# Gated cross-attention convolution block with ternary-weight quantised gated feed-forward

A Trainium2 kernel in raw Bass, and a series of changes to it. Each change is traced through the code, then its result is given.

The kernel runs five engine programs ordered only by semaphores. Tensor transposes the inputs and convolves pairwise key products with Toeplitz taps for 16 heads in each of two batch halves. Vector multiplies the results by the queries into `prod`, Pool halves the addends, and `mix` with `residual` forms `x1`. The feed-forward part turns the weights into signs with a scale, quantises the normalised `x1`, and runs `gate_up`, `hidden`, `turn_hidden` and `down` for eight batches. PSUM banks and dead SBUF regions are reused throughout: `tr`, `acc` and the three `conv` banks change roles, and `kk[:, 0]` later holds `ln2`, `xq` and `xqT`.

## The inputs

The reference program's inputs, by name, type and shape:

~~~text
x: float32 [8, 128, 256]
ctx_2048: float32 [8, 128, 256]
g_xattn: float32 [1]
g_ffn: float32 [1]
L0_xattn_ssm_kernel: float32 [16, 256]
L0_xattn_D: float32 [16]
L0_ffn_w_gate: float32 [1024, 256]
L0_ffn_w_up: float32 [1024, 256]
L0_ffn_w_down: float32 [256, 1024]
~~~

## The kernel

This version passes the check below.

~~~python
from contextlib import ExitStack
import concourse.bass as bass
from concourse import mybir
ALU = mybir.AluOpType
ACT = mybir.ActivationFunctionType
F32 = mybir.dt.float32
BF16 = mybir.dt.bfloat16
AX_X = mybir.AxisListType.X
LN_EPS = 1e-5
Q_EPS = 1e-5
ROUND = 12582912.0
P = 128
HD = 8
HB = HD // 2
PAIRS = 3 * HB * HB
GH = 4
def gated_block(nc, x, ctx_in, g_xattn, g_ffn, filt, D, w_gate, w_up, w_down, out):
    B, S, L = x.shape
    H = filt.shape[0]
    F = w_gate.shape[0]
    NH = 2
    BH = B // NH
    NP = B // 2
    LB = L // P
    KT = L // P
    FT = F // P
    NG = H // GH
    ROWS = LB * BH
    SLOTS = HD
    ACC = SLOTS // 4
    FW = 512
    NF = F // FW
    assert S == P and L == 2 * P and B == 8 and H * HD == P and F == 2 * FW
    with ExitStack() as ctx:
        def sb(name, shape, dt=F32):
            return ctx.enter_context(nc.sbuf_tensor(name, shape, dt))
        def ps(name, shape):
            return ctx.enter_context(nc.psum_tensor(name, shape, F32))
        def sem(name):
            return ctx.enter_context(nc.semaphore(name))
        x_sb = sb("x_sb", [P, B, L])
        ident = sb("ident", [P, P])
        flip = sb("flip", [P, P])
        identb = sb("identb", [P, P], BF16)
        skip = sb("skip", [H, 1])
        toep = sb("toep", [P, H, L])
        kT = sb("kT", [P, NH, NG, ROWS, GH, HD])
        qT = sb("qT", [P, NH, ROWS, H, HD])
        kk = sb("kk", [P, NH, NG, ROWS, GH, PAIRS])
        prod = sb("prod", [P, NH, SLOTS, ROWS, P])
        late = prod[:, 1].rearrange("p s r n -> p (s r n)")
        WN = F * L // P
        xn = late[:, WN:2 * WN].rearrange("p (b l) -> p b l", b=B)
        ctx_sb = sb("ctx_sb", [P, B, L])
        wint = [kT[:, 0].rearrange("p g r h i -> p (g r h i)").bitcast(BF16), sb("wint1", [P, WN], BF16)[:],
                sb("wint2", [P, WN], BF16)[:]]
        wgT = sb("wgT", [P, KT, F], BF16)
        wuT = sb("wuT", [P, KT, F], BF16)
        wdT = sb("wdT", [P, FT, L], BF16)
        x1 = ctx_sb
        ones = sb("ones", [P, P])
        free = kk[:, 0].rearrange("p g r h c -> p (g r h c)")
        ln2 = free[:, 0:B * L].rearrange("p (b l) -> p b l", b=B)
        xq = free[:, B * L:B * L * 3 // 2].bitcast(BF16).rearrange("p (b l) -> p b l", b=B)
        xqT = free[:, B * L * 3 // 2:2 * B * L].bitcast(BF16).rearrange("p (b k t) -> p b k t", b=B, k=KT)
        sig = sb("sig", [P, 2, FW])
        ffn = sb("ffn", [P, 2 * WN])
        hid = [ffn[:, 0:F], ffn[:, F:2 * F], free[:, 2 * B * L:2 * B * L + F], free[:, 2 * B * L + F:2 * B * L + 2 * F]]
        hq = ffn[:, 2 * F:3 * F].bitcast(BF16).rearrange("p (n f) -> p n f", n=2)
        hqT = ffn[:, 3 * F:4 * F].bitcast(BF16).rearrange("p (n f t) -> p n f t", n=2, t=P)
        wraw = [late[:, 0:WN], ffn[:, 0:WN], ffn[:, WN:2 * WN]]
        sigf = sig[:].rearrange("p n c -> p (n c)")
        filt_sb = sigf[0:H, 0:L]
        taps = sigf[0:H, L:2 * L + P]
        junk = sigf.bitcast(BF16)
        y_sb = x_sb
        gains = sb("gains", [P, 2])
        tg = sb("tg", [P, 2])
        warm = sb("warm", [P, 1])
        stats = sb("stats", [P, B, 6])
        mv = sb("mv", [P, B, 2])
        rstd = sb("rstd", [P, B])
        veps = sb("veps", [P, B])
        neghalf = sb("neghalf", [P, B])
        stats2 = sb("stats2", [P, B, 6])
        mv2 = sb("mv2", [P, B, 2])
        rstd2 = sb("rstd2", [P, B])
        veps2 = sb("veps2", [P, B])
        negmean = sb("negmean", [P, BH])
        wabs = sb("wabs", [P, 3])
        wscale = sb("wscale", [P, 3])
        winv = sb("winv", [P, 3])
        dscale = sb("dscale", [P, 1])
        roundc = sb("roundc", [P, 1])
        unround = sb("unround", [P, 1])
        amax = sb("amax", [P, B])
        xs = sb("xs", [P, B])
        xinv = sb("xinv", [P, B])
        xrec = sb("xrec", [P, B])
        gs = sb("gs", [P, B])
        us = sb("us", [P, B])
        hm = sb("hm", [P, B])
        hs = sb("hs", [P, B])
        xam = sb("xam", [P, B])
        hrec = sb("hrec", [P, B])
        hinv = sb("hinv", [P, B])
        os_ = sb("os_", [P, B])
        taps_dram = nc.dram_tensor("taps_dram", (H, P + L), F32, kind="Internal").ap()
        conv = ps("conv", [P, 3, 512])
        gate = ps("gate", [P, 512])
        up = ps("up", [P, 2, 512])
        tr = ps("tr", [P, 512])
        acc = ps("acc", [P, 512])
        early = [gate[:], up[:, 0, :], up[:, 1, :], acc[:]]
        turned = [b.bitcast(BF16) for b in early[0:3]]
        s_ctx = [sem(f"ctx_loaded{i}") for i in range(NH)]
        s_x = [sem(f"x_loaded{i}") for i in range(NH)]
        s_taps = sem("taps_loaded")
        s_skip = sem("skip_loaded")
        s_tapsz = sem("taps_cleared")
        s_tapsd = sem("taps_added")
        s_tapsw = sem("taps_written")
        s_toep = [sem(f"toep_loaded{i}") for i in range(NG)]
        s_g = sem("gains_loaded")
        s_w = [sem(f"w_loaded{i}") for i in range(3)]
        s_const = sem("constants_set")
        s_ident = sem("ident_set")
        s_tg = sem("tanh_done")
        s_st = sem("ln1_stats")
        s_mv = sem("ln1_meanvar")
        s_rs = sem("ln1_rstd")
        s_vp = sem("ln1_veps")
        s_xn = sem("ln1_done")
        s_early = sem("early_transposed")
        s_earlyc = sem("early_copied")
        s_kk0 = sem("first_pairs_formed")
        s_kk = sem("pairs_formed")
        s_conv = sem("head_convolved")
        s_prod = sem("head_products")
        s_add1 = sem("addends_halved_once")
        s_add = sem("addends_halved")
        s_wabs = sem("w_abs_summed")
        s_wsum = sem("w_abs_total")
        s_wsc = sem("w_scales")
        s_dsc = sem("down_scale")
        s_wround = sem("w_rounded")
        s_wT = sem("w_turned")
        s_wTc = sem("w_turned_copied")
        s_wint = sem("w_integers")
        s_mix = sem("pair_mixed")
        s_x1 = sem("residual_done")
        s_mv2 = sem("ln2_meanvar")
        s_ln2 = sem("x_scale_chain")
        s_gs = sem("gate_scale_done")
        s_nm = sem("negated_mean")
        s_center = sem("x1_centred")
        s_xinv = sem("x_inverse_scale")
        s_lnr = sem("x_rounded")
        s_vp2 = sem("ln2_veps")
        s_rs2 = sem("ln2_rstd")
        s_xq = sem("x_quantised")
        s_xqp = sem("xq_transposed")
        s_xqT = sem("xq_copied")
        s_gate = sem("gate_done")
        s_up = sem("up_done")
        s_sig = sem("sigmoid_done")
        s_hid = sem("hidden_done")
        s_hch = sem("hidden_scale_chain")
        s_os = sem("out_scale_done")
        s_hr = sem("hidden_rounded")
        s_hq = sem("hidden_quantised")
        s_hp = sem("hidden_transposed")
        s_hT = sem("hidden_copied")
        s_y = sem("ffn_done")
        s_scaled = sem("out_scaled")
        s_fin1 = sem("first_finals_done")
        s_fin = sem("final_done")
        s_out = sem("out_stored")
        block = ctx.enter_context(nc.Block())
        WSUM_AT = {0: 6, 1: 9, 2: 14}
        TURN_W_AT = {0: -1, 1: 1, 2: 5}
        DVE_PAIRS = {(0, 0): 1, (0, 2): 2, (1, 0): 3}
        POOL_PAIRS = {(0, 1): 1, (0, 3): 2, (1, 1): 3, (1, 2): 4, (1, 3): 5}
        MIX_AT = 2
        XQ_AT = 12
        GU_AT = {14: (0, 0), 15: (0, 1)}
        @block.sync
        def _(sp):
            def load_half(dst, src, s, done):
                sp.dma_start(dst[:, s * BH:(s + 1) * BH, :],
                             src[s * BH:(s + 1) * BH].rearrange("b p l -> p b l")).then_inc(done, 16)
            sp.dma_start(filt_sb, filt).then_inc(s_taps, 16)
            load_half(ctx_sb, ctx_in, 0, s_ctx[0])
            load_half(x_sb, x, 0, s_x[0])
            sp.wait_ge(s_tapsd, 2)
            sp.dma_start(taps_dram, taps).then_inc(s_tapsw, 16)
            load_half(ctx_sb, ctx_in, 1, s_ctx[1])
            sp.wait_ge(s_tapsw, 16)
            def load_toep(g):
                sp.dma_start(toep[:, g * GH:(g + 1) * GH], bass.AP(
                    taps_dram.tensor, g * GH * (P + L), [[1, P], [P + L, GH], [1, L]])).then_inc(s_toep[g], 16)
            def load_weight(i, w):
                sp.dma_start(wraw[i].rearrange("p (t d) -> p t d", d=w.shape[1]),
                             w.rearrange("(t p) d -> p t d", p=P)).then_inc(s_w[i], 16)
            load_toep(0)
            load_half(x_sb, x, 1, s_x[1])
            load_toep(1)
            load_weight(0, w_gate)
            load_toep(2)
            load_weight(1, w_up)
            load_toep(3)
            load_weight(2, w_down)
            for t in range(B):
                if t < BH:
                    sp.wait_ge(s_fin1, t + 1)
                else:
                    sp.wait_ge(s_fin, t + 1 - BH)
                sp.dma_start(out[t], y_sb[:, t, :]).then_inc(s_out, 16)
            sp.wait_ge(s_out, 16 * B)
        def hidden_bank(t):
            return (tr[:] if t < BH or t % 2 == 0 else conv[:, 0, :]).bitcast(BF16)
        def xq_bank(n):
            return (tr[:], conv[:, 2, :], tr[:])[n].bitcast(BF16)
        def out_bank(t):
            return (acc[:] if t < BH or t % 2 == 0 else conv[:, 1, :])[:, 0:L]
        def gate_bank(n):
            return gate[:] if n < NF * BH or n % 2 == 0 else conv[:, 2, :]
        def mix_bank(p):
            return (acc[:], tr[:], conv[:, 0, :], conv[:, 1, :])[p]
        def form_pairs(eng, s, g):
            kg = kT[:, s, g].rearrange("p r h i -> p (r h) i")
            og = kk[:, s, g].rearrange("p r h c -> p (r h) c")
            n = ROWS * GH
            for blk, i0, j0 in ((0, 0, 0), (1, HB, HB), (2, 0, HB)):
                o = og[:, :, blk * HB * HB:(blk + 1) * HB * HB].rearrange("p n (i j) -> p n i j", i=HB)
                a = kg[:, :, i0:i0 + HB].unsqueeze(3).to_broadcast([P, n, HB, HB])
                b = kg[:, :, j0:j0 + HB].unsqueeze(2).to_broadcast([P, n, HB, HB])
                last = eng.tensor_tensor(o, a, b, ALU.mult)
            return last
        @block.gpsimd
        def _(pool):
            pool.dma_start(skip[:], D.unsqueeze(1)).then_inc(s_skip, 16)
            nc.gpsimd.memset(ident[:], 0.0).then_inc(s_const, 1)
            nc.gpsimd.memset(identb[:], 0.0).then_inc(s_const, 1)
            nc.gpsimd.memset(flip[:], 0.0).then_inc(s_const, 1)
            pool.wait_ge(s_const, 3)
            nc.gpsimd.affine_select(out=ident[:], in_=ident[:], compare_op=ALU.not_equal, fill=1.0,
                                    base=0, pattern=[[-1, P]], channel_multiplier=1).then_inc(s_ident, 1)
            nc.gpsimd.affine_select(out=identb[:], in_=identb[:], compare_op=ALU.not_equal, fill=1.0,
                                    base=0, pattern=[[-1, P]], channel_multiplier=1).then_inc(s_ident, 1)
            nc.gpsimd.affine_select(out=flip[:], in_=flip[:], compare_op=ALU.not_equal, fill=1.0,
                                    base=1 - P, pattern=[[1, P]], channel_multiplier=1).then_inc(s_ident, 1)
            pool.dma_start(gains[:, 0:1], g_xattn.unsqueeze(0).to_broadcast([P, 1])).then_inc(s_g, 16)
            pool.dma_start(gains[:, 1:2], g_ffn.unsqueeze(0).to_broadcast([P, 1])).then_inc(s_g, 16)
            nc.gpsimd.memset(neghalf[:], -0.5).then_inc(s_const, 1)
            nc.gpsimd.memset(ones[:], 1.0).then_inc(s_const, 1)
            pool.wait_ge(s_const, 5)
            def rstd_of_half(s):
                pool.wait_ge(s_vp, s + 1)
                half = slice(s * BH, (s + 1) * BH)
                nc.gpsimd.tensor_tensor(rstd[:, half], veps[:, half], neghalf[:, half], ALU.pow).then_inc(s_rs, 1)
            def pairs(s, g):
                form_pairs(nc.gpsimd, s, g).then_inc(s_kk, 1)
            halved = [0]
            def halve(s, h0, n=GH):
                pool.wait_ge(s_prod, s * H + h0 + n)
                c = slice(h0 * HD, (h0 + n) * HD)
                lo = prod[:, s, 0:4, :, c].rearrange("p s r (h a j) -> p (s r) h a j", a=2, j=HB)
                hi = prod[:, s, 4:8, :, c].rearrange("p s r (h a j) -> p (s r) h a j", a=2, j=HB)
                for a in range(2):
                    nc.gpsimd.tensor_tensor(lo[:, :, :, a], lo[:, :, :, a], hi[:, :, :, 1 - a], ALU.add).then_inc(s_add1, 1)
                halved[0] += 1
                pool.wait_ge(s_add1, 2 * halved[0])
                nc.gpsimd.tensor_tensor(prod[:, s, 0:2, :, c], prod[:, s, 0:2, :, c], prod[:, s, 2:4, :, c],
                                        ALU.add).then_inc(s_add, 1)
            def rstd_of(n, b0, nb):
                pool.wait_ge(s_vp2, n + 1)
                nc.gpsimd.tensor_tensor(rstd2[:, b0:b0 + nb], veps2[:, b0:b0 + nb], neghalf[:, 0:nb],
                                        ALU.pow).then_inc(s_rs2, 1)
            def integers(t):
                pool.wait_ge(s_hr, t + 1)
                if t >= 2:
                    pool.wait_ge(s_hp, t - 1)
                nc.gpsimd.tensor_scalar(hq[:, t % 2, :], hid[t % 4], -ROUND, 1.0, ALU.add,
                                        ALU.mult).then_inc(s_hq, 1)
            def add_residual(t):
                pool.wait_ge(s_scaled, t + 1)
                nc.gpsimd.tensor_tensor(y_sb[:, t], y_sb[:, t], x1[:, t], ALU.add).then_inc(s_fin1, 1)
            rstd_of_half(0)
            pool.wait_ge(s_earlyc, 2)
            pairs(0, 1)
            pairs(0, 3)
            rstd_of_half(1)
            pool.wait_ge(s_earlyc, 4)
            pairs(1, 1)
            halve(0, 0)
            halve(0, 4)
            halve(0, 8)
            halve(0, 12, 2)
            halve(0, 14, 2)
            pairs(1, 2)
            pairs(1, 3)
            rstd_of(0, 0, 4)
            halve(1, 0)
            halve(1, 4)
            halve(1, 8)
            halve(1, 12, 2)
            halve(1, 14, 2)
            integers(0)
            rstd_of(1, 4, 2)
            rstd_of(2, 6, 2)
            integers(1)
            integers(2)
            add_residual(0)
            add_residual(1)
            integers(3)
            add_residual(2)
            integers(4)
            add_residual(3)
            for t in range(5, B):
                integers(t)
        @block.scalar
        def _(act):
            def copy_k(n, s, lb):
                act.wait_ge(s_early, n + 1)
                nc.scalar.copy(kT[:, s, :, lb * BH:(lb + 1) * BH].rearrange("p g b h i -> p b g (h i)"),
                               early[n % 4].rearrange("p (b g c) -> p b g c", b=BH, g=NG)).then_inc(s_earlyc, 1)
            def copy_q(n, s, lb):
                act.wait_ge(s_early, n + 1)
                nc.scalar.copy(qT[:, s, lb * BH:(lb + 1) * BH].rearrange("p b h i -> p (b h i)"),
                               early[n % 4]).then_inc(s_earlyc, 1)
            def sum_abs(i):
                act.wait_ge(s_w[i], 16)
                if i:
                    act.wait_ge(s_wabs, i)
                else:
                    act.wait_ge(s_tapsw, 16)
                nc.scalar.activation(junk, wraw[i], ACT.Abs, accum_out=wabs[:, i:i + 1]).then_inc(s_wabs, 1)
            def round_weight(i):
                act.wait_ge(s_wsc, 2 * (i + 1))
                nc.scalar.activation(wraw[i], wraw[i], ACT.Identity, bias=roundc[:],
                                     scale=winv[:, i:i + 1]).then_inc(s_wround, 1)
            def sign_weight(i):
                act.wait_ge(s_wround, i + 1)
                if i == 0:
                    act.wait_ge(s_kk, NG // 2)
                    act.wait_ge(s_kk0, NG // 2)
                nc.scalar.activation(wint[i], wraw[i], ACT.Sign, bias=unround[:]).then_inc(s_wint, 1)
            def copy_weight(i):
                for c in range(2):
                    n = 2 * i + c
                    act.wait_ge(s_wT, n + 1)
                    dst = (wgT, wuT)[i][:, c, :] if i < 2 else \
                        wdT[:, c * 4:(c + 1) * 4, :].rearrange("p f o -> p (f o)")
                    nc.scalar.copy(dst, turned[n % 3]).then_inc(s_wTc, 1)
            act.wait_ge(s_tapsz, 3)
            nc.scalar.activation(warm[:], roundc[:], ACT.Sigmoid)
            for lb in range(LB):
                copy_k(lb, 0, lb)
            for lb in range(LB):
                copy_k(2 + lb, 1, lb)
            act.wait_ge(s_g, 32)
            nc.scalar.activation(tg[:], gains[:], ACT.Tanh).then_inc(s_tg, 1)
            act.wait_ge(s_tapsz, 3)
            for lb in range(LB):
                copy_q(4 + lb, 0, lb)
            sum_abs(0)
            for lb in range(LB):
                copy_q(6 + lb, 1, lb)
            sum_abs(1)
            round_weight(0)
            sign_weight(0)
            sum_abs(2)
            round_weight(1)
            sign_weight(1)
            copy_weight(0)
            round_weight(2)
            sign_weight(2)
            copy_weight(1)
            copy_weight(2)
            act.wait_ge(s_nm, 1)
            for b in range(BH):
                nc.scalar.activation(ln2[:, b], x1[:, b], ACT.Identity, bias=negmean[:, b:b + 1]).then_inc(s_center, 1)
            act.wait_ge(s_xinv, 1)
            for b in range(BH):
                nc.scalar.activation(ln2[:, b], ln2[:, b], ACT.Identity, bias=roundc[:],
                                     scale=xinv[:, b:b + 1]).then_inc(s_lnr, 1)
            act.wait_ge(s_lnr, BH)
            nc.scalar.activation(xq[:, 0:BH].rearrange("p b l -> p (b l)"), ln2[:, 0:BH].rearrange("p b l -> p (b l)"),
                                 ACT.Identity, bias=unround[:]).then_inc(s_xq, 1)
            def copy_xq(n, b0, nb):
                act.wait_ge(s_xqp, n + 1)
                nc.scalar.copy(xqT[:, b0:b0 + nb].rearrange("p b k t -> p (b k t)"), xq_bank(n)[:, 0:nb * L]).then_inc(s_xqT, 1)
            def sigmoid(t):
                for f in range(NF):
                    n = NF * t + f
                    act.wait_ge(s_gate, n + 1)
                    if n >= 2:
                        act.wait_ge(s_hid, n - 1)
                    nc.scalar.activation(sig[:, n % 2, :], gate_bank(n), ACT.Sigmoid,
                                         scale=gs[:, t:t + 1]).then_inc(s_sig, 1)
            def round_hidden(t):
                act.wait_ge(s_hch, 4 * (t + 1))
                nc.scalar.activation(hid[t % 4], hid[t % 4], ACT.Identity, bias=roundc[:],
                                     scale=hinv[:, t:t + 1]).then_inc(s_hr, 1)
            def copy_hidden(t):
                act.wait_ge(s_hp, t + 1)
                if t >= 2:
                    act.wait_ge(s_y, t - 1)
                nc.scalar.copy(hqT[:, t % 2].rearrange("p f t -> p (f t)"), hidden_bank(t)).then_inc(s_hT, 1)
            def scale_out(t):
                act.wait_ge(s_y, t + 1)
                act.wait_ge(s_os, t + 1)
                act.wait_ge(s_x1, t // 2 + 1)
                nc.scalar.activation(y_sb[:, t], out_bank(t), ACT.Identity, scale=os_[:, t:t + 1]).then_inc(s_scaled, 1)
            act.wait_ge(s_wabs, 3)
            act.wait_ge(s_gs, 1)
            copy_xq(0, 0, 4)
            sigmoid(0)
            sigmoid(1)
            round_hidden(0)
            copy_hidden(0)
            sigmoid(2)
            round_hidden(1)
            copy_hidden(1)
            scale_out(0)
            sigmoid(3)
            round_hidden(2)
            copy_xq(1, 4, 2)
            scale_out(1)
            copy_hidden(2)
            round_hidden(3)
            act.wait_ge(s_gs, 2)
            sigmoid(4)
            copy_hidden(3)
            scale_out(2)
            sigmoid(5)
            round_hidden(4)
            scale_out(3)
            copy_xq(2, 6, 2)
            act.wait_ge(s_gs, 3)
            sigmoid(6)
            copy_hidden(4)
            round_hidden(5)
            sigmoid(7)
            copy_hidden(5)
            round_hidden(6)
            copy_hidden(6)
            round_hidden(7)
            copy_hidden(7)
        @block.vector
        def _(dve):
            nc.vector.memset(taps, 0.0).then_inc(s_tapsz, 1)
            nc.vector.memset(roundc[:], ROUND).then_inc(s_tapsz, 1)
            nc.vector.memset(unround[:], -ROUND).then_inc(s_tapsz, 1)
            dve.wait_ge(s_taps, 16)
            dve.wait_ge(s_skip, 16)
            dve.wait_ge(s_tapsz, 3)
            nc.vector.tensor_copy(taps[:, 0:L], filt_sb[:, ::-1]).then_inc(s_tapsd, 1)
            dve.wait_ge(s_tapsd, 1)
            nc.vector.tensor_tensor(taps[:, L - 1:L], taps[:, L - 1:L], skip[:], ALU.add).then_inc(s_tapsd, 1)
            def ln_stats(s):
                half = slice(s * BH, (s + 1) * BH)
                dve.wait_ge(s_x[s], 16)
                for b in range(s * BH, (s + 1) * BH):
                    nc.vector.bn_stats(stats[:, b], x_sb[:, b]).then_inc(s_st, 1)
                dve.wait_ge(s_st, (s + 1) * BH)
                for b in range(s * BH, (s + 1) * BH):
                    nc.vector.bn_aggr(mv[:, b], stats[:, b]).then_inc(s_mv, 1)
                dve.wait_ge(s_mv, (s + 1) * BH)
                nc.vector.tensor_scalar(veps[:, half], mv[:, half, 1], LN_EPS, None, ALU.add).then_inc(s_vp, 1)
            def ln_apply(s):
                dve.wait_ge(s_rs, s + 1)
                for b in range(s * BH, (s + 1) * BH):
                    nc.vector.tensor_scalar(xn[:, b].rearrange("p (a l) -> p a l", a=LB)[:, :, ::-1],
                                            x_sb[:, b].rearrange("p (a l) -> p a l", a=LB), mv[:, b, 0:1],
                                            rstd[:, b:b + 1], ALU.subtract, ALU.mult).then_inc(s_xn, 1)
            ln_stats(0)
            dve.wait_ge(s_earlyc, 2)
            form_pairs(nc.vector, 0, 0).then_inc(s_kk0, 1)
            ln_apply(0)
            form_pairs(nc.vector, 0, 2).then_inc(s_kk0, 1)
            ln_stats(1)
            def products(s, h):
                n = s * H + h
                dve.wait_ge(s_conv, n + 1)
                z = conv[:, n % 3, 0:ROWS * PAIRS].rearrange("p (r c) -> p r c", r=ROWS)
                zac = z[:, :, 0:2 * HB * HB].rearrange("p r (i j) -> p r i j", i=HD)
                zb = z[:, :, 2 * HB * HB:PAIRS].rearrange("p r (i j) -> p r i j", i=HB)
                q = qT[:, s, :, h]
                pr = prod[:, s, :, :, h * HD:(h + 1) * HD].rearrange("p s r j -> p r s j")
                nc.vector.tensor_tensor(pr[:, :, :, 0:HB], q.unsqueeze(3).to_broadcast([P, ROWS, HD, HB]),
                                        zac, ALU.mult)
                nc.vector.tensor_tensor(pr[:, :, 0:HB, HB:HD], q[:, :, 0:HB].unsqueeze(3).to_broadcast([P, ROWS, HB, HB]),
                                        zb, ALU.mult)
                nc.vector.tensor_tensor(pr[:, :, HB:HD, HB:HD], q[:, :, HB:HD].unsqueeze(3).to_broadcast([P, ROWS, HB, HB]),
                                        zb.rearrange("p r i j -> p r j i"), ALU.mult).then_inc(s_prod, 1)
            def weight_scale(i):
                dve.wait_ge(s_wsum, i + 1)
                c = slice(i, i + 1)
                nc.vector.tensor_scalar(wscale[:, c], tr[:, c], 1.0 / (F * L), Q_EPS, ALU.mult, ALU.add).then_inc(s_wsc, 1)
                dve.wait_ge(s_wsc, 2 * i + 1)
                nc.vector.reciprocal(winv[:, c], wscale[:, c]).then_inc(s_wsc, 1)
            dve.wait_ge(s_earlyc, 6)
            for h in range(H):
                if h == 3:
                    ln_apply(1)
                if h == 9:
                    form_pairs(nc.vector, 1, 0).then_inc(s_kk0, 1)
                for i in range(3):
                    if h == WSUM_AT[i] + 1:
                        weight_scale(i)
                products(0, h)
            dve.wait_ge(s_tg, 1)
            nc.vector.tensor_tensor(dscale[:], wscale[:, 2:3], tg[:, 1:2], ALU.mult).then_inc(s_dsc, 1)
            dve.wait_ge(s_wint, 1)
            def residual(p):
                dve.wait_ge(s_mix, p + 1)
                two = slice(2 * p, 2 * p + 2)
                nc.vector.scalar_tensor_tensor(
                    out=x1[:, two].rearrange("p b l -> p (b l)"), in0=mix_bank(p), scalar=tg[:, 0:1],
                    in1=x_sb[:, two].rearrange("p b l -> p (b l)"), op0=ALU.mult, op1=ALU.add).then_inc(s_x1, 1)
                dve.wait_ge(s_x1, p + 1)
                for b in (2 * p, 2 * p + 1):
                    nc.vector.bn_stats(stats2[:, b], x1[:, b]).then_inc(s_mv2, 1)
            def mean_var(b0, nb):
                dve.wait_ge(s_mv2, 2 * b0 + nb)
                for b in range(b0, b0 + nb):
                    nc.vector.bn_aggr(mv2[:, b], stats2[:, b]).then_inc(s_mv2, 1)
                dve.wait_ge(s_mv2, 2 * (b0 + nb))
                nc.vector.tensor_scalar(veps2[:, b0:b0 + nb], mv2[:, b0:b0 + nb, 1], LN_EPS, None, ALU.add).then_inc(s_vp2, 1)
            ln2_steps = [0]
            def quantise_first():
                bs = slice(0, BH)
                def step(ins):
                    ins.then_inc(s_ln2, 1)
                    ln2_steps[0] += 1
                    dve.wait_ge(s_ln2, ln2_steps[0])
                dve.wait_ge(s_center, BH)
                step(nc.vector.tensor_reduce(amax[:, bs], ln2[:, bs], AX_X, ALU.max, apply_absolute_value=True))
                dve.wait_ge(s_rs2, 1)
                step(nc.vector.tensor_tensor(xam[:, bs], amax[:, bs], rstd2[:, bs], ALU.mult))
                step(nc.vector.tensor_scalar(xs[:, bs], xam[:, bs], Q_EPS, 1.0 / 127, ALU.max, ALU.mult))
                step(nc.vector.reciprocal(xrec[:, bs], xs[:, bs]))
                nc.vector.tensor_tensor(xinv[:, bs], xrec[:, bs], rstd2[:, bs], ALU.mult).then_inc(s_xinv, 1)
                nc.vector.tensor_scalar(gs[:, bs], xs[:, bs], wscale[:, 0:1], None, ALU.mult).then_inc(s_gs, 1)
                step(nc.vector.tensor_scalar(us[:, bs], xs[:, bs], wscale[:, 1:2], None, ALU.mult))
            def quantise_x(n, b0, nb):
                bs = slice(b0, b0 + nb)
                def step(ins, wait=True):
                    ins.then_inc(s_ln2, 1)
                    ln2_steps[0] += 1
                    if wait:
                        dve.wait_ge(s_ln2, ln2_steps[0])
                for b in range(b0, b0 + nb):
                    step(nc.vector.tensor_scalar(ln2[:, b], x1[:, b], mv2[:, b, 0:1], None, ALU.subtract), b == b0 + nb - 1)
                step(nc.vector.tensor_reduce(amax[:, bs], ln2[:, bs], AX_X, ALU.max, apply_absolute_value=True))
                dve.wait_ge(s_rs2, n + 1)
                step(nc.vector.tensor_tensor(xam[:, bs], amax[:, bs], rstd2[:, bs], ALU.mult))
                step(nc.vector.tensor_scalar(xs[:, bs], xam[:, bs], Q_EPS, 1.0 / 127, ALU.max, ALU.mult))
                step(nc.vector.reciprocal(xrec[:, bs], xs[:, bs]))
                step(nc.vector.tensor_tensor(xinv[:, bs], xrec[:, bs], rstd2[:, bs], ALU.mult))
                for b in range(b0, b0 + nb):
                    step(nc.vector.tensor_scalar(ln2[:, b], ln2[:, b], xinv[:, b:b + 1], ROUND, ALU.mult, ALU.add),
                         b == b0 + nb - 1)
                nc.vector.tensor_scalar(xq[:, bs].rearrange("p b l -> p (b l)"), ln2[:, bs].rearrange("p b l -> p (b l)"),
                                        -ROUND, None, ALU.add).then_inc(s_xq, 1)
                nc.vector.tensor_scalar(gs[:, bs], xs[:, bs], wscale[:, 0:1], None, ALU.mult).then_inc(s_gs, 1)
                step(nc.vector.tensor_scalar(us[:, bs], xs[:, bs], wscale[:, 1:2], None, ALU.mult), False)
            def hidden(t):
                for f in range(NF):
                    n = NF * t + f
                    dve.wait_ge(s_sig, n + 1)
                    dve.wait_ge(s_up, n + 1)
                    if t >= 4:
                        dve.wait_ge(s_hq, t - 3)
                    elif n == 0:
                        dve.wait_ge(s_wint, 3)
                    nc.vector.tensor_tensor(hid[t % 4][:, f * FW:(f + 1) * FW], up[:, n % 2, :],
                                            sig[:, n % 2, :], ALU.mult).then_inc(s_hid, 1)
                dve.wait_ge(s_hid, NF * (t + 1))
                c = slice(t, t + 1)
                def step(k, ins):
                    ins.then_inc(s_hch, 1)
                    dve.wait_ge(s_hch, 4 * t + k)
                dve.wait_ge(s_ln2, us_ready[t])
                step(1, nc.vector.tensor_reduce(hm[:, c], hid[t % 4], AX_X, ALU.max, apply_absolute_value=True))
                step(2, nc.vector.tensor_scalar(hs[:, c], hm[:, c], us[:, c], Q_EPS, ALU.mult, ALU.max))
                step(3, nc.vector.reciprocal(hrec[:, c], hs[:, c]))
                nc.vector.tensor_scalar(hinv[:, c], hrec[:, c], us[:, c], 127.0, ALU.mult, ALU.mult).then_inc(s_hch, 1)
                nc.vector.tensor_scalar(os_[:, c], hs[:, c], dscale[:], 1.0 / 127, ALU.mult, ALU.mult).then_inc(s_os, 1)
            def final(t):
                dve.wait_ge(s_y, t + 1)
                dve.wait_ge(s_os, t + 1)
                nc.vector.scalar_tensor_tensor(
                    out=y_sb[:, t], in0=out_bank(t), scalar=os_[:, t:t + 1],
                    in1=x1[:, t], op0=ALU.mult, op1=ALU.add).then_inc(s_fin, 1)
            us_ready = {}
            for k in range(H):
                products(1, k)
                if k == MIX_AT:
                    residual(0)
                if k == MIX_AT + 1:
                    residual(1)
                    mean_var(0, 4)
                    nc.vector.tensor_scalar(negmean[:], mv2[:, 0:BH, 0], -1.0, None, ALU.mult).then_inc(s_nm, 1)
                if k == MIX_AT + 4:
                    quantise_first()
                    us_ready |= {t: ln2_steps[0] for t in range(4)}
            hidden(0)
            hidden(1)
            residual(2)
            mean_var(4, 2)
            residual(3)
            mean_var(6, 2)
            hidden(2)
            quantise_x(1, 4, 2)
            us_ready |= {t: ln2_steps[0] for t in (4, 5)}
            hidden(3)
            quantise_x(2, 6, 2)
            us_ready |= {t: ln2_steps[0] for t in (6, 7)}
            hidden(4)
            hidden(5)
            hidden(6)
            final(4)
            hidden(7)
            final(5)
            final(6)
            final(7)
        @block.tensor
        def _(pe):
            def turn_input(n, src, b0, lb):
                if n >= 4:
                    pe.wait_ge(s_earlyc, n - 3)
                for i in range(BH):
                    block_in = src[:, b0 + i, lb * P:(lb + 1) * P]
                    last = nc.tensor.transpose(early[n % 4][:, i * P:(i + 1) * P], block_in, ident[:])
                last.then_inc(s_early, 1)
            pe.wait_ge(s_ident, 3)
            pe.wait_ge(s_ctx[0], 16)
            for lb in range(LB):
                turn_input(lb, ctx_sb, 0, lb)
            pe.wait_ge(s_ctx[1], 16)
            for lb in range(LB):
                turn_input(2 + lb, ctx_sb, BH, lb)
            def convolve(s, h):
                n = s * H + h
                if h % GH == 0:
                    g = h // GH
                    if s == 0:
                        pe.wait_ge(s_toep[g], 16)
                    if (s, g) in DVE_PAIRS:
                        pe.wait_ge(s_kk0, DVE_PAIRS[s, g])
                    else:
                        pe.wait_ge(s_kk, POOL_PAIRS[s, g])
                if n >= 3:
                    pe.wait_ge(s_prod, n - 2)
                z = conv[:, n % 3, 0:ROWS * PAIRS]
                pairs = kk[:, s, h // GH, :, h % GH, :]
                half = BH * PAIRS
                nc.tensor.matmul(z[:, half:2 * half], toep[:, h, 0:P], pairs[:, 0:BH], start=True, stop=False,
                                 skip_group_check=True)
                nc.tensor.matmul(z, toep[:, h, P:L], pairs, start=False, stop=True,
                                 skip_group_check=True).then_inc(s_conv, 1)
            def sum_weight(i):
                pe.wait_ge(s_wabs, i + 1)
                pe.wait_ge(s_const, 5)
                if i:
                    pe.wait_ge(s_wsc, 2 * i - 1)
                nc.tensor.matmul(tr[:, i:i + 1], ones[:], wabs[:, i:i + 1], start=True, stop=True).then_inc(s_wsum, 1)
            def turn_weight(i):
                pe.wait_ge(s_wint, i + 1)
                for c in range(2):
                    n = 2 * i + c
                    if n >= 3:
                        pe.wait_ge(s_wTc, n - 2)
                    for q in range(8):
                        if i < 2:
                            src = wint[i][:, q * L + c * P:q * L + (c + 1) * P]
                        else:
                            f, o = c * 4 + q // 2, q % 2
                            src = wint[i][:, o * F + f * P:o * F + (f + 1) * P]
                        last = nc.tensor.transpose(turned[n % 3][:, q * P:(q + 1) * P], src, identb[:])
                    last.then_inc(s_wT, 1)
            pe.wait_ge(s_xn, BH)
            for lb in range(LB):
                turn_input(4 + lb, xn, 0, lb)
            for h in range(H):
                convolve(0, h)
                if h == 5:
                    pe.wait_ge(s_xn, 2 * BH)
                    for lb in range(LB):
                        turn_input(6 + lb, xn, BH, lb)
                for i in range(3):
                    if h == WSUM_AT[i]:
                        sum_weight(i)
            pe.wait_ge(s_earlyc, 8)
            turn_weight(0)
            def mix(p):
                s = p // 2
                pe.wait_ge(s_add, (NG + 1) * (s + 1))
                dst = mix_bank(p)
                for i in range(2):
                    for lb in range(LB):
                        c = (i * LB + lb) * P
                        for a in range(ACC):
                            last = nc.tensor.matmul(dst[:, c:c + P], prod[:, s, a, lb * BH + 2 * (p % 2) + i, :], flip[:],
                                                    start=(a == 0), stop=(a == ACC - 1))
                last.then_inc(s_mix, 1)
            def turn_xq(n, b0, nb):
                pe.wait_ge(s_xq, n + 1)
                if n == 2:
                    pe.wait_ge(s_hT, BH)
                for b in range(nb):
                    for k in range(KT):
                        c = (b * KT + k) * P
                        last = nc.tensor.transpose(xq_bank(n)[:, c:c + P], xq[:, b0 + b, k * P:(k + 1) * P], identb[:])
                last.then_inc(s_xqp, 1)
            def gate_up(t, fs=range(NF)):
                if t in (0, 4, 6):
                    pe.wait_ge(s_xqT, {0: 1, 4: 2, 6: 3}[t])
                if t == 0:
                    pe.wait_ge(s_wTc, 6)
                for f in fs:
                    n = NF * t + f
                    if n:
                        pe.wait_ge(s_sig, n if n <= NF * BH else n - 1)
                    for k in range(KT):
                        last = nc.tensor.matmul(gate_bank(n), xqT[:, t, k, :], wgT[:, k, f * FW:(f + 1) * FW],
                                                start=(k == 0), stop=(k == KT - 1))
                    last.then_inc(s_gate, 1)
                    if n >= 2:
                        pe.wait_ge(s_hid, n - 1)
                    for k in range(KT):
                        last = nc.tensor.matmul(up[:, n % 2, :], xqT[:, t, k, :], wuT[:, k, f * FW:(f + 1) * FW],
                                                start=(k == 0), stop=(k == KT - 1))
                    last.then_inc(s_up, 1)
            def turn_hidden(t):
                pe.wait_ge(s_hq, t + 1)
                for f in range(FT):
                    last = nc.tensor.transpose(hidden_bank(t)[:, f * P:(f + 1) * P], hq[:, t % 2, f * P:(f + 1) * P], identb[:])
                last.then_inc(s_hp, 1)
            def down(t):
                pe.wait_ge(s_hT, t + 1)
                if 0 < t <= BH:
                    pe.wait_ge(s_scaled, t)
                elif t > BH + 1:
                    pe.wait_ge(s_fin, t - 1 - BH)
                elif t == 0:
                    pe.wait_ge(s_x1, 2)
                for f in range(FT):
                    last = nc.tensor.matmul(out_bank(t), hqT[:, t % 2, f, :], wdT[:, f, :],
                                            start=(f == 0), stop=(f == FT - 1))
                last.then_inc(s_y, 1)
            for k in range(H):
                convolve(1, k)
                for i in range(3):
                    if k == TURN_W_AT[i]:
                        turn_weight(i)
                if k == MIX_AT:
                    mix(0)
                if k == MIX_AT + 1:
                    mix(1)
                if k == XQ_AT:
                    turn_xq(0, 0, 4)
                if k in GU_AT:
                    t, f = GU_AT[k]
                    gate_up(t, [f])
            gate_up(1)
            pe.wait_ge(s_prod, 2 * H)
            mix(2)
            mix(3)
            turn_hidden(0)
            gate_up(2)
            down(0)
            pe.wait_ge(s_hT, 1)
            turn_hidden(1)
            gate_up(3)
            down(1)
            turn_xq(1, 4, 2)
            pe.wait_ge(s_hT, 2)
            turn_hidden(2)
            gate_up(4)
            down(2)
            pe.wait_ge(s_hT, 3)
            turn_hidden(3)
            gate_up(5)
            down(3)
            turn_xq(2, 6, 2)
            pe.wait_ge(s_xqT, 3)
            gate_up(6)
            turn_hidden(4)
            down(4)
            gate_up(7)
            pe.wait_ge(s_x1, 4)
            turn_hidden(5)
            down(5)
            pe.wait_ge(s_hT, 5)
            turn_hidden(6)
            down(6)
            pe.wait_ge(s_hT, 6)
            turn_hidden(7)
            down(7)
_INS = ['x', 'ctx_2048', 'g_xattn', 'g_ffn', 'L0_xattn_ssm_kernel', 'L0_xattn_D', 'L0_ffn_w_gate', 'L0_ffn_w_up',
        'L0_ffn_w_down']
def kernel(**inputs):
    import numpy as np
    import concourse.bacc as bacc
    from concourse.bass_utils import run_bass_kernel_spmd
    nc = bacc.Bacc("TRN2", target_bir_lowering=False, num_devices=1)
    arrays, args = {}, []
    for name in _INS:
        a = np.ascontiguousarray(inputs[name])
        arrays[name] = a
        args.append(nc.dram_tensor(name, a.shape, mybir.dt.from_np(a.dtype), kind="ExternalInput").ap())
    x = inputs['x']
    args.append(nc.dram_tensor("out", x.shape, F32, kind="ExternalOutput").ap())
    gated_block(nc, *args)
    r = run_bass_kernel_spmd(nc, [arrays], core_ids=[0])
    return r.results[0]["out"]
~~~

## The check

Each version is built for the chip and then run in the instruction-level simulator with its race detector on. The run must end, and the outputs must be finite and agree with the reference within bounds. A version can fail by a data race (a PSUM bank conflict among them), a semaphore race, a deadlock, NaN or inf, wrong values, a read of memory that it has not written, or a refusal by the build. The simulator fills memory that was never written with NaN and refuses most reads of bytes that still belong to an earlier tile.

## Change 1, to the kernel above

~~~diff
--- before.py
+++ after.py
@@ -286,6 +286,19 @@
             def add_residual(t):
                 pool.wait_ge(s_scaled, t + 1)
                 nc.gpsimd.tensor_tensor(y_sb[:, t], y_sb[:, t], x1[:, t], ALU.add).then_inc(s_fin1, 1)
+            def centre(b0, nb):
+                for b in range(b0, b0 + nb):
+                    nc.gpsimd.tensor_scalar(ln2[:, b], x1[:, b], mv2[:, b, 0:1], 1.0, ALU.subtract,
+                                            ALU.mult).then_inc(s_center, 1)
+            def round_x(n, b0, nb):
+                pool.wait_ge(s_xinv, n + 1)
+                for b in range(b0, b0 + nb):
+                    nc.gpsimd.tensor_scalar(ln2[:, b], ln2[:, b], xinv[:, b:b + 1], ROUND, ALU.mult,
+                                            ALU.add).then_inc(s_lnr, 1)
+                pool.wait_ge(s_lnr, b0 + nb)
+                nc.gpsimd.tensor_scalar(xq[:, b0:b0 + nb].rearrange("p b l -> p (b l)"),
+                                        ln2[:, b0:b0 + nb].rearrange("p b l -> p (b l)"), -ROUND, 1.0, ALU.add,
+                                        ALU.mult).then_inc(s_xq, 1)
             rstd_of_half(0)
             pool.wait_ge(s_earlyc, 2)
             pairs(0, 1)
@@ -308,12 +321,16 @@
             halve(1, 14, 2)
             integers(0)
             rstd_of(1, 4, 2)
+            centre(4, 2)
+            integers(1)
             rstd_of(2, 6, 2)
-            integers(1)
+            centre(6, 2)
+            round_x(1, 4, 2)
+            add_residual(0)
             integers(2)
-            add_residual(0)
             add_residual(1)
             integers(3)
+            round_x(2, 6, 2)
             add_residual(2)
             integers(4)
             add_residual(3)
@@ -445,8 +462,8 @@
             sigmoid(7)
             copy_hidden(5)
             round_hidden(6)
+            round_hidden(7)
             copy_hidden(6)
-            round_hidden(7)
             copy_hidden(7)
         @block.vector
         def _(dve):
@@ -530,43 +547,21 @@
                 dve.wait_ge(s_mv2, 2 * (b0 + nb))
                 nc.vector.tensor_scalar(veps2[:, b0:b0 + nb], mv2[:, b0:b0 + nb, 1], LN_EPS, None, ALU.add).then_inc(s_vp2, 1)
             ln2_steps = [0]
-            def quantise_first():
-                bs = slice(0, BH)
+            def x_scales(n, b0, nb):
+                bs = slice(b0, b0 + nb)
                 def step(ins):
                     ins.then_inc(s_ln2, 1)
                     ln2_steps[0] += 1
                     dve.wait_ge(s_ln2, ln2_steps[0])
-                dve.wait_ge(s_center, BH)
+                dve.wait_ge(s_center, b0 + nb)
                 step(nc.vector.tensor_reduce(amax[:, bs], ln2[:, bs], AX_X, ALU.max, apply_absolute_value=True))
-                dve.wait_ge(s_rs2, 1)
+                dve.wait_ge(s_rs2, n + 1)
                 step(nc.vector.tensor_tensor(xam[:, bs], amax[:, bs], rstd2[:, bs], ALU.mult))
                 step(nc.vector.tensor_scalar(xs[:, bs], xam[:, bs], Q_EPS, 1.0 / 127, ALU.max, ALU.mult))
                 step(nc.vector.reciprocal(xrec[:, bs], xs[:, bs]))
                 nc.vector.tensor_tensor(xinv[:, bs], xrec[:, bs], rstd2[:, bs], ALU.mult).then_inc(s_xinv, 1)
                 nc.vector.tensor_scalar(gs[:, bs], xs[:, bs], wscale[:, 0:1], None, ALU.mult).then_inc(s_gs, 1)
                 step(nc.vector.tensor_scalar(us[:, bs], xs[:, bs], wscale[:, 1:2], None, ALU.mult))
-            def quantise_x(n, b0, nb):
-                bs = slice(b0, b0 + nb)
-                def step(ins, wait=True):
-                    ins.then_inc(s_ln2, 1)
-                    ln2_steps[0] += 1
-                    if wait:
-                        dve.wait_ge(s_ln2, ln2_steps[0])
-                for b in range(b0, b0 + nb):
-                    step(nc.vector.tensor_scalar(ln2[:, b], x1[:, b], mv2[:, b, 0:1], None, ALU.subtract), b == b0 + nb - 1)
-                step(nc.vector.tensor_reduce(amax[:, bs], ln2[:, bs], AX_X, ALU.max, apply_absolute_value=True))
-                dve.wait_ge(s_rs2, n + 1)
-                step(nc.vector.tensor_tensor(xam[:, bs], amax[:, bs], rstd2[:, bs], ALU.mult))
-                step(nc.vector.tensor_scalar(xs[:, bs], xam[:, bs], Q_EPS, 1.0 / 127, ALU.max, ALU.mult))
-                step(nc.vector.reciprocal(xrec[:, bs], xs[:, bs]))
-                step(nc.vector.tensor_tensor(xinv[:, bs], xrec[:, bs], rstd2[:, bs], ALU.mult))
-                for b in range(b0, b0 + nb):
-                    step(nc.vector.tensor_scalar(ln2[:, b], ln2[:, b], xinv[:, b:b + 1], ROUND, ALU.mult, ALU.add),
-                         b == b0 + nb - 1)
-                nc.vector.tensor_scalar(xq[:, bs].rearrange("p b l -> p (b l)"), ln2[:, bs].rearrange("p b l -> p (b l)"),
-                                        -ROUND, None, ALU.add).then_inc(s_xq, 1)
-                nc.vector.tensor_scalar(gs[:, bs], xs[:, bs], wscale[:, 0:1], None, ALU.mult).then_inc(s_gs, 1)
-                step(nc.vector.tensor_scalar(us[:, bs], xs[:, bs], wscale[:, 1:2], None, ALU.mult), False)
             def hidden(t):
                 for f in range(NF):
                     n = NF * t + f
@@ -605,7 +600,7 @@
                     mean_var(0, 4)
                     nc.vector.tensor_scalar(negmean[:], mv2[:, 0:BH, 0], -1.0, None, ALU.mult).then_inc(s_nm, 1)
                 if k == MIX_AT + 4:
-                    quantise_first()
+                    x_scales(0, 0, 4)
                     us_ready |= {t: ln2_steps[0] for t in range(4)}
             hidden(0)
             hidden(1)
@@ -614,10 +609,10 @@
             residual(3)
             mean_var(6, 2)
             hidden(2)
-            quantise_x(1, 4, 2)
+            x_scales(1, 4, 2)
             us_ready |= {t: ln2_steps[0] for t in (4, 5)}
             hidden(3)
-            quantise_x(2, 6, 2)
+            x_scales(2, 6, 2)
             us_ready |= {t: ln2_steps[0] for t in (6, 7)}
             hidden(4)
             hidden(5)
~~~

The centring, rounding and integer conversion of the last four batches move from Vector's `quantise_x` to Pool's `centre` and `round_x`, `x_scales` replaces both quantise functions, and `round_hidden(7)` goes before `copy_hidden(6)`. Two things are to be checked: whether the `s_vp2` wait in `rstd_of` also covers the `mv2` and `x1` that `centre` reads, and whether `s_center`, `s_lnr` and `s_xq`, now incremented from two engines, count in batch order.

In `mean_var(4, 2)` Vector raises `s_vp2` with the `veps2` write, issued after `dve.wait_ge(s_mv2, 2 * (b0 + nb))`. That is 12: eight from batches 0 to 3, two `bn_stats` and two `bn_aggr`. The `bn_stats` follow `dve.wait_ge(s_x1, p + 1)`. So `pool.wait_ge(s_vp2, n + 1)` with 2 covers `x1` and `mv2` of batches 4 and 5. With 3, behind an `s_mv2` of 16, it covers 6 and 7.

Scalar gives `s_center` its first four counts, and `x_scales(0, 0, 4)` waits for them before Vector reaches `mean_var(4, 2)`. Scalar's four `s_lnr` and one `s_xq` precede `sigmoid(0)`, which `hidden(0)` needs before `x_scales(1, 4, 2)` can release `round_x(1, 4, 2)` through `s_xinv`.

On Pool, the Trainium skill's GPSIMD Engine Reference page has each core finish its share of one instruction before the next. Counts 5 and 6 are therefore batches 4 and 5, and 7 and 8 are 6 and 7. The waits for 6 and 8, and `turn_xq`'s for 2 and 3, guard the right data.

Pool's new order closes no circle: `round_x(1, 4, 2)` and `round_x(2, 6, 2)` need `hidden(2)` and `hidden(3)`, whose `gate_up` calls precede `down(1)`, the first Tensor step that waits for `s_scaled`. On Scalar, `round_hidden(7)` needs `hidden(7)`, behind `final(4)`, whose `down(4)` needs `copy_hidden(4)`, an earlier Scalar call.

Verdict: it passes the check.

Result: the version passed the check.

## Change 2, to the kernel above

~~~diff
--- before.py
+++ after.py
@@ -423,14 +423,14 @@
             sigmoid(2)
             round_hidden(1)
             copy_hidden(1)
-            scale_out(0)
             sigmoid(3)
             round_hidden(2)
             copy_xq(1, 4, 2)
-            scale_out(1)
+            scale_out(0)
             copy_hidden(2)
             round_hidden(3)
             act.wait_ge(s_gs, 2)
+            scale_out(1)
             sigmoid(4)
             copy_hidden(3)
             scale_out(2)
@@ -604,7 +604,7 @@
                     residual(1)
                     mean_var(0, 4)
                     nc.vector.tensor_scalar(negmean[:], mv2[:, 0:BH, 0], -1.0, None, ALU.mult).then_inc(s_nm, 1)
-                if k == MIX_AT + 4:
+                if k == MIX_AT + 3:
                     quantise_first()
                     us_ready |= {t: ln2_steps[0] for t in range(4)}
             hidden(0)
@@ -759,7 +759,6 @@
                         turn_weight(i)
                 if k == MIX_AT:
                     mix(0)
-                if k == MIX_AT + 1:
                     mix(1)
                 if k == XQ_AT:
                     turn_xq(0, 0, 4)
~~~

`mix(1)` directly follows `mix(0)`, `quantise_first` runs one head earlier, and `scale_out(0)` and `scale_out(1)` come later in Scalar's order. Two things are to be checked: whether every wait ahead of `scale_out(0)`, `copy_xq(1)`'s on `s_xqp` included, can be met while `down(1)` waits on `s_scaled`, and whether `s_center` can reach `BH` while Vector waits in the earlier `quantise_first`.

Tensor runs `gate_up(3)`, `down(1)` and `turn_xq(1, 4, 2)` in that order, and `down(1)` stops at `pe.wait_ge(s_scaled, t)` with t = 1. Only `scale_out` raises `s_scaled`. Scalar, past `sigmoid(3)` and `round_hidden(2)`, now meets `copy_xq(1, 4, 2)` before any `scale_out`, and waits there for `s_xqp` 2. `turn_xq(0, 0, 4)` supplied 1, and the second count belongs to `turn_xq(1, 4, 2)`, behind `down(1)`.

So `s_xqp` stays at 1 and `s_scaled` at 0. Tensor needs `scale_out(0)`, which is behind Scalar's wait. Scalar needs `turn_xq(1, 4, 2)`, which is behind Tensor's wait. Pool stops too, at `add_residual(0)`.

The earlier `quantise_first` is no part of this. Centring follows `copy_weight(2)`, which needs `turn_weight(2)` after `convolve(1, 5)`. That head waits for `s_prod` 19, and `products(1, 5)` is already issued. The weight turn's own `s_wint` 3 and `s_wTc` 2 and 3 come from earlier Scalar calls, so `s_center` reaches 4. The kernel halts in the first circle.

Verdict: it deadlocks.

Result: the version deadlocked.

~~~text
DeadlockException: Deadlock detected!
simulate(): machine quiescent with 32 timeline(s) still parked — deadlock:
  core 0 I-1172: parked on DeviceAcquire { device: Engine { engine: PE, component: WAIT_STAGE }, role: OTHER, parts: DeviceParts { mask: 65535, mode: 0 } }
  core 0 I-1172: parked on SemWait { wait: SyncWait { sync_type: semaphore, id: 166, ant_name: Some("out_scaled"), wait_mode: sem_ge_imm, wait_value: Some(1), wait_reg: None }, receive_overhead_ns: 29 }
  core 0 I-1173: parked on DeviceAcquire { device: Engine { engine: PE, component: WAIT_STAGE }, role: OTHER, parts: DeviceParts { mask: 65535, mode: 0 } }
  core 0 I-1174: parked on DeviceAcquire { device: Engine { engine: PE, component: WAIT_STAGE }, role: OTHER, parts: DeviceParts { mask: 65535, mode: 0 } }
[cut]
~~~

## Change 3, to the kernel above

~~~diff
--- before.py
+++ after.py
@@ -759,7 +759,6 @@
                         turn_weight(i)
                 if k == MIX_AT:
                     mix(0)
-                if k == MIX_AT + 1:
                     mix(1)
                 if k == XQ_AT:
                     turn_xq(0, 0, 4)
~~~

Tensor issues `mix(1)` right after `mix(0)`, after head `MIX_AT` of the second half, instead of one head later. Two things are to be checked: whether every earlier use of `tr`, `weight_scale`'s reads included, is finished when `mix(1)` writes it, and whether the `s_add` count that `mix` waits for covers all the `prod` rows of the second pair at that earlier point.

`mix_bank(1)` is `tr[:]`. Its earlier writers are the three `sum_weight` matmuls, into columns 0 to 2, and its readers are `weight_scale(0)` to `weight_scale(2)`. The last read runs at h = 15, after `dve.wait_ge(s_wsum, i + 1)`, and Vector then waits for `s_wsc` 5, that read's own increment, before it issues `products(0, 15)`. That call gives `s_prod` 16, which Pool's `halve(0, 14, 2)` waits for before raising `s_add`. `mix(1)` waits for `s_add` 5, so `tr` has been read out. The bank's next user, `turn_xq(0, 0, 4)`, waits for `s_xq` 1, downstream of `residual(1)`.

`mix(0)` and `mix(1)` both have `s = p // 2` = 0 and ask for `(NG + 1) * (s + 1)` = 5. Each `halve` takes all eight rows, the `:` in `prod[:, s, 0:2, :, c]`, and the five calls cover 4 + 4 + 4 + 2 + 2 = 16 heads. Rows 2, 3, 6 and 7, which `mix(1)` reads in slots 0 and 1, are included. A sixth increment would need `s_prod` 20, but `convolve(1, 2)` is the last head issued, so `s_prod` stops at 19. The five counts are the first half's.

Verdict: it passes the check.

Result: the version passed the check.
